# A change to a kernel

A Trainium2 kernel in Tile for eight cores. Each change is traced through the code before it is run; then its result is given, and at the end why.

## The inputs

From the reference program:

~~~python
kernel_name = 'mk_seq_preln_d1_jaxref_r4_85e362'
_drawn_inputs = setup_float32
def setup_float32(seed: int=0):
    np.random.seed(seed)
    _w = jnp.asarray
    def _L0_attn_setup():
        import jax, jax.numpy as jnp
        import numpy as np
        B, S, D, H = (2, 512, 256, 16)
        HD = D // H
        key = jax.random.key(0)
        ks = jax.random.split(key, 5)
        return {'x': jax.random.normal(ks[0], (B, S, D), dtype=jnp.float32), 'qkv_w': jax.random.normal(ks[1], (3 * D, D), dtype=jnp.float32) * (1.0 / np.sqrt(D)), 'qkv_b': jax.random.normal(ks[2], (3 * D,), dtype=jnp.float32) * 0.02, 'proj_w': jax.random.normal(ks[3], (D, D), dtype=jnp.float32) * (1.0 / np.sqrt(D)), 'proj_b': jax.random.normal(ks[4], (D,), dtype=jnp.float32) * 0.02}
    _L0_attn_in = _L0_attn_setup()
    def _L0_ffn_setup():
        import jax, jax.numpy as jnp
        import numpy as np
        FP8_MAX = 448.0
        key = jax.random.key(0)
        k_x, k_w, k_b = jax.random.split(key, 3)
        B, S, IN, OUT = (4, 2048, 256, 256)
        x = jax.random.normal(k_x, (B, S, IN), dtype=jnp.float32)
        w_fp32 = jax.random.normal(k_w, (OUT, IN), dtype=jnp.float32)
        weight_fp8 = w_fp32.astype(jnp.float8_e4m3fn).astype(jnp.float32)
        bias = jax.random.normal(k_b, (OUT,), dtype=jnp.float32)
        input_scale = jnp.ones((1,), dtype=jnp.float32)
        weight_scale = jnp.ones((1,), dtype=jnp.float32)
        return {'x': x, 'weight_fp8': weight_fp8, 'bias': bias, 'input_scale': input_scale, 'weight_scale': weight_scale}
    _L0_ffn_in = _L0_ffn_setup()
    _d = {'L0_attn_x': _L0_attn_in['x'], 'L0_attn_qkv_w': _L0_attn_in['qkv_w'], 'L0_attn_qkv_b': _L0_attn_in['qkv_b'], 'L0_attn_proj_w': _L0_attn_in['proj_w'], 'L0_attn_proj_b': _L0_attn_in['proj_b'], 'L0_ffn_weight_fp8': _L0_ffn_in['weight_fp8'], 'L0_ffn_bias': _L0_ffn_in['bias'], 'L0_ffn_input_scale': _L0_ffn_in['input_scale'], 'L0_ffn_weight_scale': _L0_ffn_in['weight_scale']}
    _x0 = _d['L0_attn_x']
    _d['L0_attn_x'] = jax.random.normal(jax.random.fold_in(jax.random.key(0), 1), (16, 512, 256), dtype=_x0.dtype)
    del _x0
    return _d
def setup_float32(seed=0):
    import zlib
    import numpy as np
    out = dict(_drawn_inputs(seed))
    spreads = {}
    factors = {}
    for name, (base, spread) in spreads.items():
        noise = np.random.default_rng([zlib.crc32(name.encode()), seed]).standard_normal(out[name].shape)
        drawn = base * np.exp(spread * noise) if base else spread * noise
        out[name] = jnp.asarray(drawn.astype(out[name].dtype))
    for name, factor in factors.items():
        out[name] = (out[name] * factor).astype(out[name].dtype)
    return out
def setup_inputs():
    return {k: jnp.asarray(v).astype(jnp.bfloat16) for k, v in setup_float32(0).items()}
~~~

## The kernel

This version passes the check below.

~~~python
from contextlib import ExitStack
import numpy as np
import concourse.bass as bass
from concourse import mybir
from concourse.masks import make_identity
F32 = mybir.dt.float32
I32 = mybir.dt.int32
BF16 = mybir.dt.bfloat16
ALU = mybir.AluOpType
ACTF = mybir.ActivationFunctionType
P = 128
S = 512
D = 256
H = 16
NB = 2
NT = S // P
GROUPS = [list(range(8))]
CHUNKS = [(0, 0, 2), (0, 2, 2), (1, 0, 2), (1, 2, 1), (1, 3, 1)]
def input_shard_spec():
    return {"L0_attn_x": (("core_a", "core_b", "hbm"), None, None)}
def kernel(tc, ins, outs):
    nc = tc.nc
    eng = mybir.EngineType
    with ExitStack() as es:
        const = es.enter_context(tc.sbuf_pool(name="const", bufs=1))
        every = [const.tile([P, 8, nq * D], BF16, name=f"every{c}") for c, (_, _, nq) in enumerate(CHUNKS)]
        cc = es.enter_context(
            tc.collective(replica_groups=GROUPS, shared_outs=[e[:] for e in every], sems=len(CHUNKS) + 1)
        )
        es.enter_context(tc.manual_schedule(engines={eng.PE, eng.Activation, eng.DVE, eng.Pool}))
        body(tc, nc, es, const, ins, outs[0], every, cc)
def body(tc, nc, es, const, ins, out, every, cc):
    work = es.enter_context(tc.sbuf_pool(name="work", bufs=2))
    small = es.enter_context(tc.sbuf_pool(name="small", bufs=4))
    ptp = es.enter_context(tc.sbuf_pool(name="ptp", bufs=8))
    psS = es.enter_context(tc.psum_pool(name="psS", bufs=3))
    psO = es.enter_context(tc.psum_pool(name="psO", bufs=1))
    psM = es.enter_context(tc.psum_pool(name="psM", bufs=1))
    x_d = ins["L0_attn_x"]
    bt = const.tile([6, P], BF16, name="bt")
    zeros = const.tile([P, S], BF16, name="zeros")
    nc.gpsimd.memset(zeros[:, 0:2], 0.0)
    nc.vector.memset(zeros[:], 0.0)
    x_sb = [const.tile([P, NT, D], BF16, name=f"x{b}") for b in range(NB)]
    wqkv = const.tile([P, 6, D], BF16, name="wqkv")
    wp = const.tile([P, 2, D], BF16, name="wp")
    wf = const.tile([P, 2, D], BF16, name="wf")
    w_d = ins["L0_attn_qkv_w"].rearrange("(c p) d -> p c d", p=P)
    xr = [x_d[b].rearrange("(p t) d -> p t d", p=P) for b in range(NB)]
    qb = ins["L0_attn_qkv_b"]
    nc.sync.dma_start(out=x_sb[0][:, 0:2, :], in_=xr[0][:, 0:2, :])
    nc.scalar.dma_start(out=wqkv[:, 0:4:2, :], in_=w_d[:, 0:4:2, :])
    nc.sync.dma_start(out=wqkv[:, 1:4:2, :], in_=w_d[:, 1:4:2, :])
    nc.sync.dma_start(out=x_sb[0][:, 2:4, :], in_=xr[0][:, 2:4, :])
    nc.sync.dma_start(out=wqkv[:, 4:6, :], in_=w_d[:, 4:6, :])
    nc.sync.dma_start(out=bt[:], in_=qb.rearrange("(k p) -> k p", p=P))
    nc.sync.dma_start(out=wp[:], in_=ins["L0_attn_proj_w"].rearrange("(c p) d -> p c d", p=P))
    nc.sync.dma_start(out=wf[:], in_=ins["L0_ffn_weight_fp8"].rearrange("(c p) d -> p c d", p=P))
    pb_row = const.tile([1, 2, D], BF16, name="pb_row")
    nc.sync.dma_start(out=pb_row[:, 0, :], in_=ins["L0_attn_proj_b"].rearrange("(o d) -> o d", o=1))
    nc.sync.dma_start(out=pb_row[:, 1, :], in_=ins["L0_ffn_bias"].rearrange("(o d) -> o d", o=1))
    sc_in = const.tile([P, 2], BF16, name="sc_in")
    for i, n in enumerate(("L0_ffn_input_scale", "L0_ffn_weight_scale")):
        nc.sync.dma_start(out=sc_in[:, i : i + 1], in_=ins[n].rearrange("(o d) -> o d", o=1).to_broadcast([P, 1]))
    nc.sync.dma_start(out=x_sb[1][:], in_=xr[1])
    ident = const.tile([P, P], BF16, name="ident")
    make_identity(nc, ident[:])
    mask = const.tile([P, 2], F32, name="mask")
    iota = const.tile([P, 1], I32, name="iota")
    nc.gpsimd.iota(iota[:], pattern=[[0, 1]], base=0, channel_multiplier=1)
    nhalf = const.tile([P, 8], F32, name="nhalf")
    nc.gpsimd.memset(nhalf[:], -0.5)
    ones = const.tile([P, P], BF16, name="ones")
    nc.gpsimd.memset(ones[:], 1.0)
    vaug = [const.tile([P, NT, H, 32], BF16, name=f"vaug{b}") for b in range(NB)]
    wqkT = const.tile([P, 2, 2, D], BF16, name="wqkT")
    wvT = const.tile([P, 2, D], BF16, name="wvT")
    wpT = const.tile([P, 2, D], BF16, name="wpT")
    wfT = const.tile([P, 2, D], BF16, name="wfT")
    qT = [const.tile([P, 4, S], BF16, name=f"qT{b}") for b in range(NB)]
    kT = [const.tile([P, 2, S], BF16, name=f"kT{b}") for b in range(NB)]
    xn = [const.tile([P, NT, D], BF16, name=f"xn{b}") for b in range(NB)]
    xnT = [const.tile([P, 2, S], BF16, name=f"xnT{b}") for b in range(NB)]
    xb = [const.tile([P, NT, D], F32, name=f"xb{b}") for b in range(NB)]
    A = [const.tile([P, NT, D], BF16, name=f"A{b}") for b in range(NB)]
    R = const.tile([P, NB, NT, 4, 4], F32, name="R")
    bqk = const.tile([P, 6], F32, name="bqk")
    bqm = const.tile([P, 2, 2], F32, name="bqm")
    bv = const.tile([P, 2], BF16, name="bv")
    bias_bc = const.tile([P, 2, D], F32, name="bias_bc")
    cs = const.tile([P, 1], F32, name="cs")
    cs_abs = const.tile([P, 1], F32, name="cs_abs")
    is2 = const.tile([P, 2], F32, name="is2")
    def ps(pool, tag, shape, dt=F32):
        return pool.tile(shape, dt, name=tag, tag=tag)
    def norm_stats(srcs, mv):
        sts = [small.tile([P, 6], F32, name="st") for _ in srcs]
        for st, s in zip(sts, srcs):
            nc.vector.bn_stats(out=st[:], in_=s)
        for i, st in enumerate(sts):
            nc.vector.bn_aggr(out=mv[:, i, :], in_=st[:])
    def rstd(mv, rs, n):
        nc.gpsimd.tensor_scalar(out=rs, in0=mv[:, :, 1], scalar1=1.0, scalar2=1e-5, op0=ALU.mult, op1=ALU.add)
        nc.gpsimd.tensor_tensor(out=rs, in0=rs, in1=nhalf[:, :n], op=ALU.pow)
    mv0 = [const.tile([P, 2, 2], F32, name=f"mv0_{i}") for i in range(4)]
    rs0 = [const.tile([P, 2], F32, name=f"rs0_{i}") for i in range(4)]
    def ln_stats(b, hf):
        i = 2 * b + hf
        norm_stats([x_sb[b][:, 2 * hf + u, :] for u in range(2)], mv0[i])
        rstd(mv0[i], rs0[i][:], 2)
    def ln_norm(b, hf):
        i = 2 * b + hf
        for u in range(2):
            nc.vector.tensor_scalar(
                out=xn[b][:, 2 * hf + u, :], in0=x_sb[b][:, 2 * hf + u, :], scalar1=mv0[i][:, u, 0:1],
                scalar2=rs0[i][:, u : u + 1], op0=ALU.subtract, op1=ALU.mult,
            )
    def ln_norm_pool(b, hf):
        i = 2 * b + hf
        nm = const.tile([P, 2], F32, name=f"nm{i}")
        nc.gpsimd.tensor_tensor(out=nm[:], in0=mv0[i][:, :, 0], in1=rs0[i][:], op=ALU.mult)
        nc.gpsimd.tensor_scalar(out=nm[:], in0=nm[:], scalar1=-1.0, scalar2=0.0, op0=ALU.mult, op1=ALU.add)
        for u in range(2):
            nc.gpsimd.tensor_scalar(
                out=xn[b][:, 2 * hf + u, :], in0=x_sb[b][:, 2 * hf + u, :], scalar1=rs0[i][:, u : u + 1],
                scalar2=nm[:, u : u + 1], op0=ALU.mult, op1=ALU.add,
            )
    def ln_T(b, ts, pool, tag):
        pt = ps(pool, tag, [P, 2, len(ts) * P], BF16)
        for u, t in enumerate(ts):
            for k in range(2):
                nc.tensor.transpose(pt[:, k, u * P : (u + 1) * P], xn[b][:, t, k * P : (k + 1) * P], ident[:])
        nc.vector.tensor_copy(xnT[b][:, :, ts[0] * P : (ts[-1] + 1) * P], pt[:])
    def proj_mm(dst, b, w, G, c0, n):
        for k in range(2):
            nc.tensor.matmul(
                dst, lhsT=wqkT[:, k, w, G * P : (G + 1) * P], rhs=xnT[b][:, k, c0 : c0 + n], start=(k == 0),
                stop=(k == 1), skip_group_check=True,
            )
    def q_evac(pq, b, G, par, c0, n):
        nc.vector.tensor_scalar(
            out=qT[b][:, 2 * G + par, c0 : c0 + n], in0=pq, scalar1=mask[:, par : par + 1],
            scalar2=bqm[:, G, par : par + 1], op0=ALU.mult, op1=ALU.add,
        )
    def kproj(b, G, c0, n):
        pk = ps(psM, "m", [P, n])
        proj_mm(pk[:], b, 1, G, c0, n)
        nc.vector.tensor_scalar_add(kT[b][:, G, c0 : c0 + n], pk[:], bqk[:, 2 + G : 3 + G])
    def qproj(b, G, hf):
        pq = ps(psM, "m", [P, D])
        proj_mm(pq[:], b, 0, G, hf * D, D)
        for par in range(2):
            q_evac(pq[:], b, G, par, hf * D, D)
    def vproj(b, hf):
        vproj_evac(b, hf, vproj_mm(b, hf, psM, "m"))
    def vproj_mm(b, hf, pool, tag):
        pv = ps(pool, tag, [P, 2, D])
        for u in range(2):
            for k in range(2):
                t = 2 * hf + u
                nc.tensor.matmul(
                    pv[:, u, :], lhsT=xnT[b][:, k, t * P : (t + 1) * P], rhs=wvT[:, k, :], start=(k == 0),
                    stop=(k == 1), skip_group_check=True,
                )
        return pv
    def vproj_evac(b, hf, pv):
        nc.vector.tensor_copy(
            vaug[b][:, 2 * hf : 2 * hf + 2, :, 0:16], pv[:].rearrange("p t (h i) -> p t h i", i=16)
        )
    def w_T(pt, w, cs_):
        for k in range(2):
            for i, c in enumerate(cs_):
                nc.tensor.transpose(pt[:, k, i, :], w[:, c, k * P : (k + 1) * P], ident[:])
    def wpf_T():
        pt = ps(psM, "m", [P, 2, 2, 2, P], BF16)
        w_T(pt[:, 0], wp, (0, 1))
        w_T(pt[:, 1], wf, (0, 1))
        for i, wT in enumerate((wpT, wfT)):
            nc.vector.tensor_copy(wT[:].rearrange("p k e -> p (k e)"), pt[:, i].rearrange("p k c e -> p (k c e)"))
    rows = const.tile([1, 2, D], BF16, name="rows")
    rhi = const.tile([1, D], F32, name="rhi")
    def bias_rows():
        pv = ps(psM, "m", [1, D])
        for k in range(2):
            nc.tensor.matmul(pv[:], lhsT=bv[:, k : k + 1], rhs=wpT[:, k, :], start=(k == 0), stop=(k == 1))
        nc.vector.tensor_add(rhi[:], pv[:], pb_row[:, 0, :])
        nc.vector.tensor_copy(rows[:, 0, :], rhi[:])
        nc.vector.tensor_sub(rows[:, 1, :], rhi[:], rows[:, 0, :])
        sin32 = const.tile([P, 1], F32, name="sin32")
        nc.vector.tensor_copy(sin32[:], sc_in[:, 0:1])
        nc.vector.tensor_mul(cs[:], sc_in[:, 0:1], sc_in[:, 1:2])
        isneg = const.tile([P, 1], F32, name="isneg")
        nc.vector.tensor_scalar(out=isneg[:], in0=sin32[:], scalar1=0.0, scalar2=-2.0, op0=ALU.is_lt, op1=ALU.mult)
        nc.vector.tensor_scalar_add(isneg[:], isneg[:], 1.0)
        nc.vector.tensor_mul(cs_abs[:], cs[:], isneg[:])
        nc.vector.tensor_mul(is2[:, 0:1], sin32[:], sin32[:])
        nc.vector.tensor_scalar_mul(is2[:, 1:2], is2[:, 0:1], 1e-5)
    def bias_all():
        pb = ps(psM, "m", [P, 2, D])
        for i, (lo, hi) in enumerate(((rows[:, 0, :], rows[:, 1, :]), (pb_row[:, 1, :], None))):
            nc.tensor.matmul(pb[:, i, :], lhsT=ones[0:1, :], rhs=lo, start=True, stop=hi is None, skip_group_check=True)
            if hi is not None:
                nc.tensor.matmul(pb[:, i, :], lhsT=ones[0:1, :], rhs=hi, start=False, stop=True, skip_group_check=True)
        nc.vector.tensor_copy(bias_bc[:], pb[:])
        add_bias(0)
    def add_bias(b):
        nc.gpsimd.tensor_tensor(
            out=xb[b][:], in0=x_sb[b][:], in1=bias_bc[:, 0:1, :].to_broadcast([P, NT, D]), op=ALU.add
        )
    rounds = []
    for c, (b, q0, nq) in enumerate(CHUNKS):
        kn = 4 // nq
        for g in range(4):
            for k0 in range(0, NT, kn):
                rounds.append((c, b, q0, nq, g, list(range(k0, k0 + kn))))
    NR = len(rounds)
    s_tiles, p_tiles = {}, {}
    o_all = ps(psO, "o", [P, 2, 2 * P])
    o_tile = [None, 1]
    def scores(r):
        c, b, q0, nq, g, kts = rounds[r]
        ts = [ps(psS, "s", [P, 2, len(kts), nq * P]) for _ in range(2)]
        s_tiles[r] = ts
        for ki, kt in enumerate(kts):
            for j in range(4):
                nc.tensor.matmul(
                    ts[j // 2][:, j % 2, ki, :], lhsT=kT[b][32 * j : 32 * j + 32, g // 2, kt * P : (kt + 1) * P],
                    rhs=qT[b][32 * j : 32 * j + 32, g, q0 * P : (q0 + nq) * P], start=True, stop=True,
                    skip_group_check=True,
                )
    def exps(r):
        p_tiles[r] = []
        for t in s_tiles.pop(r):
            pT = ptp.tile(list(t.shape), BF16, name="pT", tag="pT")
            nc.scalar.activation(pT[:], t[:], ACTF.Exp, scale=0.25)
            p_tiles[r].append(pT)
    def pv(r, warm_cols=0):
        c, b, q0, nq, g, kts = rounds[r]
        ng = 2 if nq == 1 else 1
        if kts[0] == 0 and g % ng == 0:
            o_tile[1] ^= 1
            o = o_tile[0] = o_all[:, o_tile[1]].rearrange("p (a g b c) -> p a g b c", a=nq, g=ng, b=4)
            nc.tensor.matmul(
                o.rearrange("p a g b c -> p (a g b c)"), lhsT=zeros[:, 0:P], rhs=zeros[:, 0 : nq * ng * P],
                start=True, stop=False, skip_group_check=True,
            )
        o = o_tile[0]
        for _ in range(0, warm_cols, 2 * P):
            nc.tensor.matmul(
                o.rearrange("p a g b c -> p (a g b c)")[:, 0 : 2 * P], lhsT=zeros[:, 0:P], rhs=zeros[:, 0 : 2 * P],
                start=False, stop=False, skip_group_check=True,
            )
        pts = p_tiles.pop(r)
        for j in range(4):
            for ki, kt in enumerate(kts):
                for q in range(nq):
                    nc.tensor.matmul(
                        o[:, q, g % ng, j, :], lhsT=pts[j // 2][:, j % 2, ki, q * P : (q + 1) * P],
                        rhs=vaug[b][:, kt, 8 * (g // 2) + 2 * j + g % 2, :], start=False, stop=(kt == NT - 1),
                        skip_group_check=True,
                    )
        if kts[-1] != NT - 1 or g % ng != ng - 1:
            return
        if ng == 1:
            rr = R[:, b, q0 : q0 + nq, g, :]
            nc.vector.reciprocal(rr, o[:, :, 0, :, 16])
            nc.vector.tensor_tensor(
                out=A[b][:, q0 : q0 + nq, P * (g // 2) : P * (g // 2) + P].rearrange(
                    "p t (j s i) -> p t j s i", s=2, i=16
                )[:, :, :, g % 2, :],
                in0=o[:, :, 0, :, 0:16], in1=rr.unsqueeze(3).to_broadcast([P, nq, 4, 16]), op=ALU.mult,
            )
        else:
            G = g // 2
            rr = R[:, b, q0, 2 * G : 2 * G + 2, :]
            nc.vector.reciprocal(rr, o[:, 0, :, :, 16])
            nc.vector.tensor_tensor(
                out=A[b][:, q0, P * G : P * G + P].rearrange("p (j s i) -> p s j i", s=2, i=16),
                in0=o[:, 0, :, :, 0:16], in1=rr.unsqueeze(3).to_broadcast([P, 2, 4, 16]), op=ALU.mult,
            )
    def send(c, res, parts):
        b, q0, nq = CHUNKS[c]
        dst = out.rearrange("(r b) (p t) d -> b p r t d", b=NB, p=P)[b][:, :, q0 : q0 + nq, :]
        dst = dst.rearrange("p r t d -> p r (t d)")
        sems = [cc.sems[c + i] for i in range(len(parts))]
        for (p0, p1), sem in zip(parts, sems):
            inc = cc.remote_dma_broadcast_einops(
                every[c][p0:p1], res[p0:p1], remote_sem=sem, repeat="R p f -> S p R f"
            )
            cc.wait_inc(sem, inc, acquire=[every[c][p0:p1]])
        for p0, p1 in parts:
            nc.sync.dma_start(out=dst[p0:p1], in_=every[c][p0:p1])
    def post(c):
        b, q0, nq = CHUNKS[c]
        n = nq * P
        aT = work.tile([P, 2, n], BF16, name=f"aT{nq}")
        x1 = work.tile([P, nq, D], F32, name=f"x1{nq}")
        x1b = work.tile([P, nq, D], F32, name=f"x1b{nq}")
        y = work.tile([P, nq, D], F32, name=f"y{nq}")
        cc_ = work.tile([P, nq, D], F32, name=f"c{nq}")
        xq = work.tile([P, nq, D], BF16, name=f"xq{nq}")
        xqT = work.tile([P, 2, n], BF16, name=f"xqT{nq}")
        res = const.tile([P, nq, D], BF16, name=f"res{c}")
        def transposes(src, t0):
            pt = ps(psM, "m", [P, 2, n], BF16)
            for u in range(nq):
                for k in range(2):
                    nc.tensor.transpose(pt[:, k, u * P : (u + 1) * P], src[:, t0 + u, k * P : (k + 1) * P], ident[:])
            return pt
        def linear(lT, wT):
            pp = ps(psM, "m", [P, nq, D])
            for u in range(nq):
                for k in range(2):
                    nc.tensor.matmul(
                        pp[:, u, :], lhsT=lT[:, k, u * P : (u + 1) * P], rhs=wT[:, k, :], start=(k == 0),
                        stop=(k == 1), skip_group_check=True,
                    )
            return pp
        def s1():
            pt = transposes(A[b], q0)
            nc.vector.tensor_copy(aT[:], pt[:])
        mv = small.tile([P, nq, 2], F32, name=f"mv{nq}")
        rs = small.tile([P, nq], F32, name=f"rs{nq}")
        def s2():
            pp = linear(aT, wpT)
            nc.vector.tensor_add(x1[:], pp[:], xb[b][:, q0 : q0 + nq, :])
        def s2b():
            norm_stats([x1[:, u, :] for u in range(nq)], mv)
            nc.gpsimd.tensor_scalar(
                out=rs[:], in0=mv[:, :, 1], scalar1=is2[:, 0:1], scalar2=is2[:, 1:2], op0=ALU.mult, op1=ALU.add
            )
            nc.gpsimd.tensor_tensor(out=rs[:], in0=rs[:], in1=nhalf[:, :nq], op=ALU.pow)
        def s3():
            for u in range(nq):
                nc.vector.tensor_scalar(
                    out=y[:, u, :], in0=x1[:, u, :], scalar1=mv[:, u, 0:1], scalar2=rs[:, u : u + 1],
                    op0=ALU.subtract, op1=ALU.mult,
                )
        def s3b():
            nc.vector.tensor_scalar(
                out=cc_[:].bitcast(I32), in0=y[:].bitcast(I32), scalar1=0x7F800000, scalar2=0x00400000,
                op0=ALU.bitwise_and, op1=ALU.bitwise_or,
            )
            nc.vector.tensor_scalar(
                out=cc_[:], in0=cc_[:], scalar1=1.5 * 2.0**-6, scalar2=2.0**20, op0=ALU.max, op1=ALU.mult
            )
        def s4():
            for u in range(nq):
                e = nc.gpsimd if u == 1 else nc.vector
                e.tensor_tensor(out=y[:, u, :], in0=y[:, u, :], in1=cc_[:, u, :], op=ALU.add)
                e.tensor_tensor(out=xq[:, u, :], in0=y[:, u, :], in1=cc_[:, u, :], op=ALU.subtract)
        def s4b():
            nc.gpsimd.tensor_tensor(
                out=x1b[:], in0=x1[:], in1=bias_bc[:, 1:2, :].to_broadcast([P, nq, D]), op=ALU.add
            )
        def s5():
            pt = transposes(xq, 0)
            nc.vector.tensor_scalar(out=xqT[:], in0=pt[:], scalar1=448.0, scalar2=-448.0, op0=ALU.min, op1=ALU.max)
        def s6():
            pp = linear(xqT, wfT)
            nc.vector.scalar_tensor_tensor(
                out=res[:], in0=pp[:], scalar=cs_abs[:], in1=x1b[:], op0=ALU.mult, op1=ALU.add
            )
            send(c, res[:].rearrange("p t d -> p (t d)"), [(0, P)])
        return [(s1, 2 * n), (s2, 4 * n), (s2b, 0), (s3, 0), (s3b, 0), (s4, 0), (s4b, 0), (s5, 2 * n), (s6, 4 * n)]
    def post_last(c, hook1, hook2):
        b, q0, nq = CHUNKS[c]
        aT = work.tile([P, 2, P], BF16, name="aTl")
        x1 = const.tile([P, D], F32, name="x1l")
        x1b = const.tile([P, D], F32, name="x1bl")
        y = const.tile([P, D], F32, name="yl")
        c1 = const.tile([P, D], F32, name="cl")
        xq = const.tile([P, D], BF16, name="xql")
        xqT = const.tile([P, 2, P], BF16, name="xqTl")
        res = const.tile([P, D], BF16, name="resl")
        mv = small.tile([P, 1, 2], F32, name="mvl")
        sd = small.tile([P, 1], F32, name="sdl")
        pp = ps(psS, "s", [P, D])
        def residual():
            nc.tensor.matmul(pp[:], lhsT=ident[:], rhs=x_sb[b][:, q0, :], start=True, stop=False, skip_group_check=True)
            for i in range(2):
                nc.tensor.matmul(
                    pp[:], lhsT=ones[0:1, :], rhs=rows[:, i, :], start=False, stop=False, skip_group_check=True
                )
        def half(k):
            pt = ps(psS, "s", [P, P], BF16)
            nc.tensor.transpose(pt[:], A[b][:, q0, k * P : (k + 1) * P], ident[:])
            nc.scalar.copy(aT[:, k, :], pt[:])
            nc.tensor.matmul(
                pp[:], lhsT=aT[:, k, :], rhs=wpT[:, k, :], start=False, stop=(k == 1), skip_group_check=True
            )
        def rest():
            norm_stats([pp[:]], mv)
            nc.scalar.copy(x1[:], pp[:])
            nc.scalar.activation(sd[:], mv[:, 0, 1:2], ACTF.Sqrt, bias=is2[:, 1:2], scale=is2[:, 0:1])
            nc.gpsimd.tensor_tensor(out=x1b[:], in0=x1[:], in1=bias_bc[:, 1, :], op=ALU.add)
            hook1()
            nc.vector.reciprocal(sd[:], sd[:])
            hs = [slice(0, P), slice(P, D)]
            for h in hs:
                nc.vector.tensor_scalar(
                    out=y[:, h], in0=x1[:, h], scalar1=mv[:, 0, 0:1], scalar2=sd[:], op0=ALU.subtract, op1=ALU.mult
                )
            for h in hs:
                nc.vector.tensor_scalar(
                    out=c1[:, h].bitcast(I32), in0=y[:, h].bitcast(I32), scalar1=0x7F800000, scalar2=0x00400000,
                    op0=ALU.bitwise_and, op1=ALU.bitwise_or,
                )
            for h in hs:
                nc.vector.tensor_scalar(
                    out=c1[:, h], in0=c1[:, h], scalar1=1.5 * 2.0**-6, scalar2=2.0**20, op0=ALU.max, op1=ALU.mult
                )
            for h in hs:
                nc.vector.tensor_add(y[:, h], y[:, h], c1[:, h])
            for h in hs:
                nc.vector.tensor_sub(xq[:, h], y[:, h], c1[:, h])
            hook2()
            for k, h in enumerate(hs):
                pt = ps(psS, "s", [P, P], BF16) if k == 0 else ps(psM, "m", [P, P], BF16)
                nc.tensor.transpose(pt[:], xq[:, h], ident[:])
                nc.vector.tensor_scalar(
                    out=xqT[:, k, :], in0=pt[:], scalar1=448.0, scalar2=-448.0, op0=ALU.min, op1=ALU.max
                )
            pf = ps(psS, "s", [P, D])
            for k in range(2):
                nc.tensor.matmul(
                    pf[:], lhsT=xqT[:, k, :], rhs=wfT[:, k, :], start=(k == 0), stop=(k == 1), skip_group_check=True
                )
            nc.vector.scalar_tensor_tensor(
                out=res[:], in0=pf[:], scalar=cs_abs[:], in1=x1b[:], op0=ALU.mult, op1=ALU.add
            )
            send(c, res[:], [(0, 64), (64, P)])
        return residual, half, rest
    def warm(n):
        w = ps(psO, "o", [P, S])
        for _ in range(n):
            nc.tensor.matmul(w[:], lhsT=zeros[:, 0:P], rhs=zeros[:], start=True, stop=True, skip_group_check=True)
    nc.vector.tensor_scalar(
        out=iota[:], in0=iota[:], scalar1=4, scalar2=1, op0=ALU.logical_shift_right, op1=ALU.bitwise_and
    )
    nc.vector.tensor_copy(mask[:, 1:2], iota[:])
    nc.vector.tensor_scalar(out=mask[:, 0:1], in0=mask[:, 1:2], scalar1=-1.0, scalar2=1.0, op0=ALU.mult, op1=ALU.add)
    warm(3)
    for G in range(2):
        pt = ps(psS, "s", [P, 2, 2, P], BF16)
        w_T(pt, wqkv, (G, 2 + G))
        nc.scalar.copy(wqkT[:, :, :, G * P : (G + 1) * P], pt[:])
    ln_stats(0, 0)
    ln_stats(0, 1)
    for b in range(NB):
        nc.gpsimd.memset(vaug[b][:], 1.0)
    ln_norm(0, 0)
    pt = ps(psS, "s", [P, 2, 2, P], BF16)
    warm(1)
    w_T(pt, wqkv, (4, 5))
    warm(1)
    nc.scalar.copy(wvT[:].rearrange("p k e -> p (k e)"), pt[:].rearrange("p k c e -> p (k c e)"))
    pbt = ps(psO, "o", [P, 6], BF16)
    nc.tensor.transpose(pbt[:], bt[:], ident[0:6, 0:6])
    nc.scalar.copy(bqk[:], pbt[:])
    nc.scalar.copy(bv[:], pbt[:, 4:6])
    for par in range(2):
        nc.scalar.activation(bqm[:, :, par], pbt[:, 0:2], ACTF.Copy, scale=mask[:, par : par + 1])
    ln_T(0, (0, 1), psM, "m")
    ln_norm(0, 1)
    pk = ps(psS, "s", [P, S])
    pq = ps(psS, "s", [P, S])
    proj_mm(pk[:, 0:D], 0, 1, 0, 0, D)
    proj_mm(pq[:, 0:D], 0, 0, 0, 0, D)
    nc.scalar.activation(kT[0][:, 0, 0:D], pk[:, 0:D], ACTF.Identity, bias=bqk[:, 2:3])
    q_evac(pq[:, 0:D], 0, 0, 0, 0, D)
    ln_T(0, (2, 3), psM, "m")
    q_evac(pq[:, 0:D], 0, 0, 1, 0, D)
    pv01 = vproj_mm(0, 0, psO, "o")
    vproj_evac(0, 0, pv01)
    scores(0)
    def f(fn, *args):
        return lambda: fn(*args)
    F = {r: [] for r in range(NR + 1)}
    T = {r: [] for r in range(NR + 1)}
    def add(lst, r, cols, fn, *args):
        lst[r].append((f(fn, *args), cols))
    def place(c, spots):
        for (lst, r), item in zip(spots, post(c)):
            lst[r].append(item)
    pre = {0: [f(kproj, 0, 0, D, D)]}
    add(T, 0, 512, warm, 1)
    add(T, 0, 1024, vproj, 0, 1)
    add(F, 2, 1024, kproj, 0, 1, 0, S)
    add(T, 2, 512, qproj, 0, 1, 0)
    add(T, 3, 1024, wpf_T)
    add(T, 4, 512, bias_rows)
    add(T, 5, 768, bias_all)
    add(F, 6, 512, qproj, 0, 0, 1)
    add(T, 7, 0, ln_stats, 1, 0)
    add(T, 7, 0, ln_norm_pool, 1, 0)
    add(F, 8, 512, qproj, 0, 1, 1)
    add(T, 9, 0, ln_stats, 1, 1)
    add(T, 9, 0, ln_norm_pool, 1, 1)
    place(0, [(T, 8), (F, 9), (F, 10), (T, 12), (F, 13), (T, 14), (T, 15), (F, 16), (F, 19)])
    add(T, 11, 1024, ln_T, 1, (0, 1, 2, 3), psM, "m")
    add(F, 12, 1024, kproj, 1, 0, 0, S)
    add(T, 13, 1024, vproj, 1, 0)
    add(F, 14, 512, qproj, 1, 0, 0)
    add(F, 15, 1024, vproj, 1, 1)
    place(1, [(T, 16), (F, 17), (T, 18), (T, 20), (F, 21), (F, 22), (F, 22), (T, 23), (F, 24)])
    add(T, 17, 1024, kproj, 1, 1, 0, S)
    add(F, 18, 512, qproj, 1, 1, 0)
    add(T, 19, 0, add_bias, 1)
    add(T, 21, 512, qproj, 1, 0, 1)
    add(F, 23, 512, qproj, 1, 1, 1)
    place(2, [(T, 24), (F, 25), (F, 25), (T, 26), (T, 26), (F, 27), (T, 27), (F, 28), (T, 29)])
    place(3, [(T, 28), (F, 29), (F, 29), (T, 30), (T, 30), (F, 31), (T, 31), (F, 32), (F, 32)])
    for r in range(NR):
        exps(r)
        for fn in pre.get(r, []):
            fn()
        if r > 0:
            pv(r - 1, 1024 - sum(n for _, n in F[r] + T[r]) if 3 <= r < 29 else 0)
        for fn, _ in F[r]:
            fn()
        if r + 1 < NR:
            scores(r + 1)
        for fn, _ in T[r]:
            fn()
    residual, half, rest = post_last(len(CHUNKS) - 1, lambda: None, F[NR][1][0])
    residual()
    half(0)
    root = const.tile([P, 1], F32, name="root")
    nc.scalar.activation(root[:], is2[:, 0:1], ACTF.Sqrt)
    pv(NR - 1)
    F[NR][0][0]()
    half(1)
    rest()
~~~

## The check

Each version is built for the chip and then run in the instruction-level simulator with its race detector on. The run must end, and the outputs must be finite and agree with the reference within bounds. A version can fail by a data race, a semaphore race, a deadlock, NaN or inf, wrong values, a read of memory that it has not written, or a refusal by the build. The simulator fills memory that was never written with NaN and refuses most reads of bytes that still belong to an earlier tile. Tile gives a tile its slot at its first write; tiles of one tag take their slots in the order in which the code first writes them, while other ready work may be reordered; a deadlock over slots is found when the kernel is built.

## Change 1, to the kernel above

~~~diff
--- before.py
+++ after.py
@@ -217,6 +217,7 @@
     s_tiles, p_tiles = {}, {}
     o_all = ps(psO, "o", [P, 2, 2 * P])
     o_tile = [None, 1]
+    reads = [[], []]
     def scores(r):
         c, b, q0, nq, g, kts = rounds[r]
         ts = [ps(psS, "s", [P, 2, len(kts), nq * P]) for _ in range(2)]
@@ -235,18 +236,27 @@
             nc.scalar.activation(pT[:], t[:], ACTF.Exp, scale=0.25)
             p_tiles[r].append(pT)
     def pv(r, warm_cols=0):
+        def mm(*args, after=(), **kw):
+            i = nc.tensor.matmul(*args, **kw).ins
+            for d in after:
+                tc.add_manual_dep(
+                    i, d.name, mybir.DependencyInfo(mybir.DependencyClass.Sync, mybir.DependencyReason.DATA)
+                )
+            for d in reads[1 - o_tile[1]]:
+                tc.declare_no_dep(i, d, reason="the other half of the bank")
         c, b, q0, nq, g, kts = rounds[r]
         ng = 2 if nq == 1 else 1
         if kts[0] == 0 and g % ng == 0:
             o_tile[1] ^= 1
+            own, reads[o_tile[1]] = reads[o_tile[1]], []
             o = o_tile[0] = o_all[:, o_tile[1]].rearrange("p (a g b c) -> p a g b c", a=nq, g=ng, b=4)
-            nc.tensor.matmul(
+            mm(
                 o.rearrange("p a g b c -> p (a g b c)"), lhsT=zeros[:, 0:P], rhs=zeros[:, 0 : nq * ng * P],
-                start=True, stop=False, skip_group_check=True,
+                start=True, stop=False, skip_group_check=True, after=own,
             )
         o = o_tile[0]
         for _ in range(0, warm_cols, 2 * P):
-            nc.tensor.matmul(
+            mm(
                 o.rearrange("p a g b c -> p (a g b c)")[:, 0 : 2 * P], lhsT=zeros[:, 0:P], rhs=zeros[:, 0 : 2 * P],
                 start=False, stop=False, skip_group_check=True,
             )
@@ -254,7 +264,7 @@
         for j in range(4):
             for ki, kt in enumerate(kts):
                 for q in range(nq):
-                    nc.tensor.matmul(
+                    mm(
                         o[:, q, g % ng, j, :], lhsT=pts[j // 2][:, j % 2, ki, q * P : (q + 1) * P],
                         rhs=vaug[b][:, kt, 8 * (g // 2) + 2 * j + g % 2, :], start=False, stop=(kt == NT - 1),
                         skip_group_check=True,
@@ -263,8 +273,8 @@
             return
         if ng == 1:
             rr = R[:, b, q0 : q0 + nq, g, :]
-            nc.vector.reciprocal(rr, o[:, :, 0, :, 16])
-            nc.vector.tensor_tensor(
+            i0 = nc.vector.reciprocal(rr, o[:, :, 0, :, 16])
+            i1 = nc.vector.tensor_tensor(
                 out=A[b][:, q0 : q0 + nq, P * (g // 2) : P * (g // 2) + P].rearrange(
                     "p t (j s i) -> p t j s i", s=2, i=16
                 )[:, :, :, g % 2, :],
@@ -273,11 +283,12 @@
         else:
             G = g // 2
             rr = R[:, b, q0, 2 * G : 2 * G + 2, :]
-            nc.vector.reciprocal(rr, o[:, 0, :, :, 16])
-            nc.vector.tensor_tensor(
+            i0 = nc.vector.reciprocal(rr, o[:, 0, :, :, 16])
+            i1 = nc.vector.tensor_tensor(
                 out=A[b][:, q0, P * G : P * G + P].rearrange("p (j s i) -> p s j i", s=2, i=16),
                 in0=o[:, 0, :, :, 0:16], in1=rr.unsqueeze(3).to_broadcast([P, 2, 4, 16]), op=ALU.mult,
             )
+        reads[o_tile[1]] = [i0.ins, i1.ins]
     def send(c, res, parts):
         b, q0, nq = CHUNKS[c]
         dst = out.rearrange("(r b) (p t) d -> b p r t d", b=NB, p=P)[b][:, :, q0 : q0 + nq, :]
~~~

### Trace

1. Hunks in order.
 - `reads = [[], []]`: two Python lists, one per half of `o_all`.
 - `mm(...)` wraps `nc.tensor.matmul`. It adds a Sync edge to each instruction in `after`, and calls `tc.declare_no_dep` against each instruction in `reads[1 - o_tile[1]]`.
 - The start of a group swaps `reads[o_tile[1]]` into `own`. The opening zeros matmul goes through `mm` with `after=own`.
 - The warm-up and P·V matmuls go through `mm` with no `after`.
 - Both evacuation branches keep the reciprocal and multiply as `i0`, `i1`; `reads[o_tile[1]] = [i0.ins, i1.ins]` follows.
 - Shapes, pools, tags and collective semaphores are unchanged. The only memory concerned is `o_all`.

2. Layout of `o_all`. `ps(psO, "o", [P, 2, 2 * P])` in F32 is 2·256·4 = 2048 bytes per partition. That is exactly one bank, over all four quadrants. Half 0 is bytes 0–1023 and half 1 is bytes 1024–2047. The pool budget agrees: `psS` has three slots of [P,2,2,256] F32, 4096 bytes or two banks each, so 6, plus 1 for `psO` and 1 for `psM`, 8 in all. The halves share a bank in every quadrant.

3. The Python bookkeeping by hand. `o_tile[1]` starts at 1.
 - pv(0), g=0: toggles to 0; `own` is []; `reads[1]` is [], so nothing is dropped.
 - pv(1), end of g=0: `reads[0]` = its two DVE reads.
 - pv(2), g=1: toggles to 1; `own` = []; every matmul drops its edge to `reads[0]`, the g=0 reads.
 - pv(3): same drops; at its end `reads[1]` = the g=1 reads.
 - pv(4), g=2: toggles to 0; `own` = the g=0 reads, tied by Sync to the zeros matmul; the drops are against the g=1 reads.
 - A late one-query chunk has ng=2 and kn=4, so it opens at even g and evacuates at odd g; the lists rotate in the same way.
 The names exist before use: `o_tile[1]` is toggled before the first `mm` call of a group, and `reads` is defined before `pv` runs.

4. Is reuse of the same half still ordered? pv(4)'s zeros matmul overwrites half 0, last read by the g=0 reciprocal and multiply. `after=own` names both with a Sync edge. Later matmuls of pv(4) and pv(5) follow on TensorE, whose matmuls start and complete in program order. The write-after-read on the same bytes is closed by `after=own`.

5. Does `start=True` in one half spoil the other half? The Trainium skill's PSUM page says the flag clears written bits over the whole bank while the data stays. The earlier group's matmuls are all issued before the next group's start, so no later accumulation needs those bits. Its DVE reads would see the retained data. Values survive that clear.

6. Can a matmul in one half now run while VectorE reads the other half? The old tracker serialized the pair because they share a bank. `declare_no_dep` takes away exactly that edge, so another chain is needed: a TensorE instruction between the two that waits on a DVE instruction at or after `i1`. DVE follows the written order under `manual_schedule`.

7. Early trip, the g=0 reads at pv(1), in iteration r=2. Afterwards F[2] has `kproj(0,1,0,S)`, whose DVE evacuation comes after `i1`. T[2] has `qproj(0,1,0)`, whose psM tile (bufs=1) needs the slot released by that evacuation. TensorE therefore waits past the reads before pv(2). This trip is ordered by accident through the `psM` slot.

8. Next trip, the g=1 reads at pv(3), in iteration r=4. TensorE work between them and pv(4)'s zeros matmul in iteration 5:
 - F[4] is empty: no `add(F, 4, ...)` and no `place` at (F, 4).
 - `scores(5)`: g=2, so `kT[0][..., 1, :]` from kproj at F[2] and `qT[0]` index 2 from qproj at T[2], both DVE writes before pv(3). Its `psS` slots are released by ScalarE `exps`.
 - T[4] is `bias_rows`: its matmuls need the `psM` slot, `wpT` and `bv`. The slot and `wpT` were finished by `wpf_T` at T[3], whose DVE copies come before pv(3). `bv` came from a ScalarE copy in the prologue. The adds of `bias_rows` come after its matmuls.
 - `exps(4)` and `exps(5)` run on ScalarE and wait for scores and `ptp` slots, released by TensorE; neither waits for DVE.
 No wait in this list reaches `i0` or `i1` of g=1.

9. The opening matmul of pv(4) reads only `zeros`, and its `after=own` names the g=0 reads, an older DVE point. It writes half 0, columns 0–255, while `nc.vector.reciprocal(rr, o[:, :, 0, :, 16])` and the multiply may still be reading half 1. Nothing orders the pair. The scores and bias matmuls in between only take up time, which is no ordering.

10. Do disjoint columns excuse it? The Trainium skill's PSUM page says a TensorE write and a VectorE read in one bank and quadrant collide even at disjoint columns, and the hardware neither stalls nor arbitrates; readers mostly get wrong data. Both accesses span partitions 0–127, so all four quadrants coincide. The comment "the other half of the bank" states the hazard rather than removing it.

11. Remaining places. `i0.ins` and `nc.tensor.matmul(...).ins` keep operands as before, so no new operand legality arises. The Sync edges point to older DVE instructions whose inputs are earlier matmuls, so no cycle appears. `add_manual_dep` is called without `reason`; whether that argument is compulsory is not printed. The evacuation reads keep their edges from their own matmuls. `post_last` and `send` do not touch `o_all`.

12. Weighing. The same-half reuse, bookkeeping, accumulation values and absence of a wait cycle hold up. The fault is the dropped order between pv(3)'s VectorE reads and pv(4)'s TensorE writes in the single `o_all` bank, absent from the ordering on every schedule even if the times happen not to overlap. The forecast is a PSUM bank conflict reported as a data race; the residual doubt is whether the detector counts disjoint bytes of one bank.

Verdict before the run: it fails with a data race (chance of passing: 21 in 100).

### Result

The version failed with a data race.

~~~text
concourse.bass_interp.WorkerRaceCondition: Worker process crashed during simulation: 1 (exit code 1), 2 (exit code 1), 3 (exit code 1), 4 (exit code 1), 5 (exit code 1), 6 (exit code 1), 7 (exit code 1), 8 (exit code 1)
Worker 1 raised bass_rust.PsumBankConflict: PSUM bank conflict (core 0): PE WRITE(o_197) and the earlier DVE READ(o_197) both use PSUM bank 6, partitions 0-31, and nothing orders them: the earlier instruction is DVE instruction #32 and engine PE is only synchronized with DVE instructions through #30. Two engines may not access one 2048-byte PSUM bank within the same 32-partition quadrant at the same time, reads included and whether or not their bytes overlap (here partitions 0-127 on DVE and 0-127 on PE): the bank is one single-ported RAM per partition and the hardware does not arbitrate. On t [cut]
Prior Instruction I-495 : DVE TensorTensor wait:S[DVE_88]>=31 out=[dt.bfloat16@A0_177_set+16:[[1024, 128], [256, 2], [32, 4], [1, 16]]] in=[dt.float32@o_197_set+256:[[512, 128], [32, 8], [1, 16]], dt.float32@R_179_set+4:[[128, 128], [16, 2], [1, 4], [0, 16]]] op=AluOpType.mult  update:S[DVE_88]++1 layer=timed_kernel
Current Instruction I-525 :  PE Matmult out=[dt.float32@o_197_set:[[512, 128], [1, 256]]] in=[dt.bfloat16@zeros_126_set:[[512, 128], [1, 256]], dt.bfloat16@zeros_126_set:[[512, 128], [1, 128]]] start_tensor_calc=True stop_tensor_calc=False tile_size=(128, 128) tile_position=(0, 0) ldweights=False  layer=timed_kernel
Prior Instruction Traceback:
File "kernel.py", line 31, in kernel
body(tc, nc, es, const, ins, outs[0], every, cc)
File "kernel.py", line 530, in body
~~~

## Trying a fix

Steps 8 to 10 found this: I-525 opens half 0 of `o_197` in bank 6, while I-495, DVE #32, reads half 1; PE is synchronized through #30 only. A repair can give each half its own bank; two `psS` slots instead of three make room.

~~~diff
--- before.py
+++ after.py
@@ -34,5 +34,5 @@
     small = es.enter_context(tc.sbuf_pool(name="small", bufs=4))
     ptp = es.enter_context(tc.sbuf_pool(name="ptp", bufs=8))
-    psS = es.enter_context(tc.psum_pool(name="psS", bufs=3))
+    psS = es.enter_context(tc.psum_pool(name="psS", bufs=2))
     psO = es.enter_context(tc.psum_pool(name="psO", bufs=1))
     psM = es.enter_context(tc.psum_pool(name="psM", bufs=1))
@@ -216,5 +216,5 @@
     NR = len(rounds)
     s_tiles, p_tiles = {}, {}
-    o_all = ps(psO, "o", [P, 2, 2 * P])
+    o_all = ps(psO, "o", [P, 2, S])
     o_tile = [None, 1]
     reads = [[], []]
@@ -250,5 +250,5 @@
             o_tile[1] ^= 1
             own, reads[o_tile[1]] = reads[o_tile[1]], []
-            o = o_tile[0] = o_all[:, o_tile[1]].rearrange("p (a g b c) -> p a g b c", a=nq, g=ng, b=4)
+            o = o_tile[0] = o_all[:, o_tile[1], 0 : 2 * P].rearrange("p (a g b c) -> p a g b c", a=nq, g=ng, b=4)
             mm(
                 o.rearrange("p a g b c -> p (a g b c)"), lhsT=zeros[:, 0:P], rhs=zeros[:, 0 : nq * ng * P],
~~~

Half 1 now starts 2048 bytes after half 0, so the dropped edges join different banks, while `after=own` guards reuse. The banks are 4 + 2 + 1 = 7 of 8. The new risk is a slot deadlock in `psS`, but `exps(r)` is written before `scores(r + 1)`, the prologue holds at most two tiles, and `post_last` holds `pp` plus one. Chance of passing: 88 in 100.

The patched version passed the check.

The run confirms that the build and the detector accept one bank per half and two `psS` slots; the patched version was not run on a chip. The patch cures the fault and keeps the change's overlap. It gives up the third `psS` slot, so the first tile of `scores(r + 1)` waits for `exps(r)` to release one. The other place to mend is the `declare_no_dep` loop, whose removal would restore the order and undo the change's aim.

## Why change 1 failed

The deciding rule stands in the message and in the Trainium skill's PSUM page: two engines may not share a bank and quadrant at once, whatever the columns. In the passing kernel, automatic same-bank ordering within the tensor protected these lines. By the same rule a chip would be harmed too when the two overlap, with an error and mostly wrong read data; not run.

The trace in hindsight. The forecast before the run of change 1 was right. Steps 8 and 9 decided it. Step 7's accidental `psM` ordering for the first trip agrees with the first report falling at g=1.

Recounted: 4096 bytes per `psS` slot, 6+1+1 banks, `o_all` filling one bank, and the toggles 0, 1, 0 at pv(0), pv(2), pv(4). In the patched version `o_all` fills two banks and `psS` four, so that seven of the eight are used.

The result settles step 12's doubt: the detector does object to disjoint bytes of one bank. It also settles step 11's: this build accepted `add_manual_dep` without `reason`. The patched version passed, so the check found no other fault once each half had its own bank.

To carry over. When a change removes a dependency between two engines' accesses to PSUM, reads included, because they use different columns, compute whether both lie in one 2048-byte PSUM bank and quadrant. If they do, look for another wait on each trip, since one accidentally ordered trip does not cover the next.
